# A change to a kernel

A Trainium2 kernel in raw Bass. Each change is traced through the code before it is run; then its result is given, and at the end why.

## The inputs

From the reference program:

~~~python
kernel_name = 'mk_macaron_d1_jaxref_r8_4f45bb'
~~~

The reference program's inputs, by name, type and shape:

~~~text
L0_attn_x: float32 [8, 1024, 128]
L0_attn_time_decay: float32 [128]
L0_attn_time_first: float32 [128]
L0_attn_time_mix_k: float32 [1, 1, 128]
L0_attn_time_mix_v: float32 [1, 1, 128]
L0_attn_time_mix_r: float32 [1, 1, 128]
L0_attn_Wk: float32 [128, 128]
L0_attn_Wv: float32 [128, 128]
L0_attn_Wr: float32 [128, 128]
L0_attn_Wo: float32 [128, 128]
L0_ffn_Wq: float32 [128, 512]
L0_ffn_Wkv: float32 [128, 1024]
L0_ffn_Ws: float32 [128, 8]
L0_ffn_Wo: float32 [8, 64, 128]
L0_ffn_bo: float32 [8, 128]
~~~

## The kernel

This version passes the check below. Parts that the changes do not touch are left out, as marked.

~~~python
from contextlib import ExitStack
import concourse.bass as bass
from concourse import mybir
F32 = mybir.dt.float32
F32R = mybir.dt.float32r
BF16 = mybir.dt.bfloat16
I32 = mybir.dt.int32
U32 = mybir.dt.uint32
ALU = mybir.AluOpType
ACT = mybir.ActivationFunctionType
AX = mybir.AxisListType
P = 128
NB, T, C = 8, 1024, 128
NT = T // P
H, DH, TOPK = 8, 64, 3
NS = (TOPK * T + H * (P - 1)) // P
SLOTS = NS * P
EPS = 1e-5
NEG_INF = -1e38
SCALE = DH ** -0.5
GATE_CHAIN, WKV_CHAIN = 46, 7
WORK = 6336
AHEAD, SCORED, BEHIND = 3, 2, 2
STATS_STEP, LN_STEP, TURN_STEP, LOGIT_STEP, RANK_STEP, KEY_STEP = 4, 8, 8, 9, 15, NS - SCORED
VALUE_TILES = {-3: (0, 1, 2), -2: (3, 4, 5), -1: (6, 7)}
class Chain:
    def __init__(self, eng, sem, start, passed=None):
        self.eng, self.sem, self.start, self.passed, self.n = eng, sem, start, passed, 0
    def done(self, ins):
        self.n += 1
        ins.then_inc(self.sem, 1)
    def wait(self):
        self.eng.wait_ge(self.sem, self.start + self.n)
        if self.passed is not None:
            self.eng.sem_inc(self.passed, 1)
    def link(self, ins):
        self.done(ins)
        self.wait()
class Tile:
    def __init__(self, t, least, half):
        self.t, self.least, self.par, self.same = t, least, least % 2, half
    def live(self):
        return 0 <= self.least < NS
class Step:
    def __init__(self, s, i=None):
        self.s, self.i = s, i
    def tile(self, c):
        t = self.s + c
        if self.i is None:
            return Tile(t, t, t // 2)
        return Tile(self.i * 2 + t, t, self.i + t // 2)
def pipeline(eng, step, between):
    s = -AHEAD
    for stop, looped in ((10, 0), (14, 1), (16, 0), (26, 1), (NS + BEHIND, 0)):
        if looped:
            with eng.Fori(0, (stop - s) // 2) as i:
                for par in range(2):
                    step(Step(s + par, i))
            s = stop
        while s < stop:
            between(s)
            step(Step(s))
            s += 1
def build(nc, x_in, time_decay, time_first, mix_k, mix_v, mix_r, rk_w, rv_w, rr_w, ro_w,
          q_w, kv_w, s_w, o_w, o_b, out):
    ctx = ExitStack()
    with ctx:
        def sb(name, shape, dt=F32):
            return ctx.enter_context(nc.sbuf_tensor(name, shape, dt))
        def sem(name):
            return ctx.enter_context(nc.semaphore(name))
        x_slots = nc.dram_tensor("x_slots", (2 * SLOTS, C), F32, kind="Internal").ap()
        y_slots = nc.dram_tensor("y_slots", (2 * SLOTS, C), F32, kind="Internal").ap()
        x = sb("x", [P, NB * T])
        with ExitStack() as early:
            def lent(name, n):
                return early.enter_context(nc.sbuf_tensor(name, [P, n], F32))
# ... lines 78 to 85 left out
        V = sb("V", [P, H, NT, 2, DH], F32R)
        xn = sb("xn", [P, NT * C])
# ... lines 88 to 93 left out
        GT = sb("GT", [P, H, C])
        wv = sb("wv", [P, H * DH])
        wo = sb("wo", [P, H * C])
        bias = sb("bias", [NT * H, T])
        gT = sb("gT", [NT * H, P])
# ... lines 99 to 110 left out
        stats = sb("stats", [P, NT, 6])
        mv = sb("mv", [P, NT, 2])
        rstd = sb("rstd", [P, 2, NT])
# ... lines 114 to 129 left out
        at = 0
        def take(*shape):
            nonlocal at
            n = 1
            for d in shape:
                n *= d
            names = "abc"[:len(shape)]
            v = work[:, at:at + n]
            at += n
            if len(shape) > 1:
                v = v.rearrange(f"p ({' '.join(names)}) -> p {' '.join(names)}", **dict(zip(names, shape)))
            return v
# ... lines 142 to 148 left out
        y_sb = take(2, C)
        assert at <= work.shape[1], at
        at = 0
        wq_raw, wk_raw = take(512), take(512)
        wqT, wkT = take(H, C)[0:DH], take(H, C)[0:DH]
        zeros = take(C)
        rw_raw = take(4, C)
        ones_f, ones_h, iota_f = take(P), take(H, H), take(32 * H // 4 * 4)
        iota_i = iota_f.bitcast(I32)
        assert at <= work.shape[1]
        S = ctx.enter_context(nc.psum_tensor("S", [P, 2, T], F32))
        TP = ctx.enter_context(nc.psum_tensor("TP", [P, T], F32))
        OB = ctx.enter_context(nc.psum_tensor("OB", [P, 512], F32))
        MB = ctx.enter_context(nc.psum_tensor("MB", [P, 512], F32))
        xT_ps, y_ps, gT_ps = MB[:, 0:128], MB[:, 128:256], MB[0:NT * H, 256:384]
        logit_ps, rank_ps, count_ps = MB[:, 384:448], MB[:, 384:448], MB[:, 448:456]
        o_ps = OB[:, 0:2 * P]
        loaded, x_loaded, zeroed, consts, pool_setup = sem("loaded"), sem("x_loaded"), sem("zeroed"), sem("consts"), sem("pool_setup")
        w_turned, w_copied = sem("w_turned"), sem("w_copied")
        g_made, g_copied = sem("g_made"), sem("g_copied")
        cols_made, bias_made = sem("cols_made"), sem("bias_made")
        stats_made, mv_made, rstd_made, xn_made = sem("stats_made"), sem("mv_made"), sem("rstd_made"), sem("xn_made")
        xn_turned, xT_made = sem("xn_turned"), sem("xT_made")
        logits_made, eg_made, eg1_made, sg_made = sem("logits_made"), sem("eg_made"), sem("eg1_made"), sem("sg_made")
        mask_made, rank_made, rank_copied = sem("mask_made"), sem("rank_made"), sem("rank_copied")
        slots_made, scattered = sem("slots_made"), sem("scattered")
        a_made, a_hi_made, a_lo_made = sem("a_made"), sem("a_hi_made"), sem("a_lo_made")
        v_made, v_hi_made, v_lo_made = sem("v_made"), sem("v_hi_made"), sem("v_lo_made")
        xs_loaded = [sem(f"xs_loaded{i}") for i in range(2)]
        xs_turned, xs_hi_made, xs_lo_made = sem("xs_turned"), sem("xs_hi_made"), sem("xs_lo_made")
        s_made, max_made, p_made = sem("s_made"), sem("max_made"), sem("p_made")
        p_turned, pT_hi_made, pT_lo_made = sem("p_turned"), sem("pT_hi_made"), sem("pT_lo_made")
        v_now_made, o_made, rden_made, oT_made = sem("v_now_made"), sem("o_made"), sem("rden_made"), sem("oT_made")
        oT_half, y_made, y_copied = sem("oT_half"), sem("y_made"), sem("y_copied")
        dense_made, gT_turned, gT_made, b_made, b_added = (sem("dense_made"), sem("gT_turned"), sem("gT_made"),
                                                           sem("b_made"), sem("b_added"))
        y_stored = [sem(f"y_stored{i}") for i in range(2)]
        y_gathered, ffn_done = [sem(f"y_gathered{j}") for j in range(TOPK)], sem("ffn_done")
# ... lines 187 to 194 left out
        passed = sem("passed")
        NCONST = 13
        NLOAD = 1 + 6 + 4 + 5
        NDMA = TOPK * NT * 16
        COMBINE = 8
        block = ctx.enter_context(nc.Block())
        V_all = V[:, :, :, :, :].rearrange("p h n a d -> p (h n a d)")
        def head_on(eng, b, t):
            return nc.values_load(head_of[0:1, bass.ds((b % 2) * 32 + t, 1)], engines=[eng.engine], min_val=0, max_val=H - 1,
                                  skip_runtime_bounds_check_because="it counts the heads that start no later than the "
                                  "tile, less one: head 0 always does, and there are H")
        def key_heads(s):
            return range(2 * (s - KEY_STEP), 2 * (s - KEY_STEP) + 2)
        def runs(eng, layer, run):
            with eng.Fori(0, NB - 1) as b:
                run(b, b + layer * NB, True)
            run(NB - 1, NB - 1 + layer * NB, False)
        @block.sync
        def _(sp):
            def load_x(b, sem):
                sp.dma_start(x[:, b * T:(b + 1) * T].rearrange("p (n c) -> p n c", c=C),
                             x_in[b].rearrange("(n p) c -> p n c", p=P)).then_inc(sem, 16)
# ... lines 217 to 225 left out
            for n in range(NT):
                sp.dma_start(bias[n * H:(n + 1) * H, n * C:(n + 1) * C], o_b).then_inc(bias_made, 16)
            for i, w in enumerate((rk_w, rv_w, rr_w, ro_w)):
                sp.dma_start(rw_raw[:, i, :], w).then_inc(loaded, 16)
# ... lines 230 to 234 left out
            for half in (x_slots[0:SLOTS], x_slots[SLOTS:2 * SLOTS], y_slots[SLOTS:2 * SLOTS]):
                sp.dma_start(half.rearrange("(n p) c -> p n c", p=P),
                             zeros.unsqueeze(1).broadcast_to([P, NS, C])).then_inc(zeroed, 16)
            for b in range(1, NB):
                load_x(b, x_loaded)
            def load(b, f, a):
                first = (b % 2) * SLOTS
                sp.dma_start(xs[:, a.par, :], x_slots[bass.ds(first + a.t * P, P), :]).then_inc(xs_loaded[a.par], 16)
            def load_first_two(b, f):
                sp.wait_ge(scattered, (f + 1) * NDMA)
                for t in range(2):
                    load(b, f, Tile(t, t, 0))
            def run(b, f, more):
                def step(st):
                    a = st.tile(AHEAD + 1)
                    if a.least >= 2 and a.live():
                        sp.wait_ge(xs_turned, f * NS + a.t - 1)
                        load(b, f, a)
                    if more and st.s == NS:
                        sp.wait_ge(xs_turned, f * NS + NS)
                        load_first_two(b + 1, f + 1)
                    y = st.tile(-BEHIND)
                    if y.live():
                        sp.wait_ge(y_copied, f * NS + y.t + 1)
                        sp.dma_start(y_slots[bass.ds((b % 2) * SLOTS + y.t * P, P), :], y_sb[:, y.par, :]).then_inc(y_stored[y.par], 16)
                pipeline(sp, step, lambda s: None)
            for layer in range(2):
# ... lines 262 to 265 left out
        def _(pool):
# ... lines 267 to 285 left out
            def root(r):
                pool.wait_ge(mv_made, r + 1)
                pool.sem_inc(passed, 1)
                pool.tensor_scalar(rstd[:, 0, :], mv[:, :, 1], EPS, None, ALU.add).then_inc(pow_chain, 1)
                pool.wait_ge(pow_chain, r + 1)
                pool.tensor_tensor(rstd[:, 1, :], rstd[:, 0, :], powr[:, :], ALU.pow).then_inc(rstd_made, 1)
            def gates(b, f, first=False):
                ch = Chain(pool, gate_chain, f * GATE_CHAIN, passed)
                low = lower[:, :, :].unsqueeze(1).broadcast_to([P, NT, H, H])
                def total(src, tmp, dst):
                    ch.link(pool.tensor_tensor(tmp[..., 0:4], src[..., 0:4], src[..., 4:8], ALU.add))
                    ch.link(pool.tensor_tensor(tmp[..., 0:2], tmp[..., 0:2], tmp[..., 2:4], ALU.add))
                    ch.link(pool.tensor_tensor(dst, tmp[..., 0:1], tmp[..., 1:2], ALU.add))
                def by_head(i):
                    return small[:, i, :].rearrange("p (n h) -> p n h", h=H)
# ... lines 301 to 318 left out
                ch.link(pool.tensor_scalar(half, sg, 0.5, None, ALU.mult))
                pool.tensor_tensor(dense_w, mask, half, ALU.mult).then_inc(dense_made, 1)
                pool.tensor_copy(mask_b[:, :, :], mask).then_inc(mask_made, 1)
                ch.link(pool.tensor_tensor(c1, mask.unsqueeze(2).broadcast_to([P, NT, H, H]), low, ALU.mult))
# ... lines 323 to 356 left out
                total(pick, tmp, slot_f[:, :, :].unsqueeze(3))
                pool.tensor_scalar(slot_next[:, :, :], slot_f[:, :, :], flip[:, 0:1], None, ALU.add).then_inc(slots_made, 1)
                pool.wait_ge(slots_made, f + 1)
                pool.sem_inc(passed, 1)
# ... lines 361 to 363 left out
                for j in range(TOPK):
                    for n in range(NT):
                        pool.indirect_dma_start(
                            out=x_slots, out_offset=bass.IndirectOffsetOnAxis(ap=slot_next[:, j, n:n + 1], axis=0),
                            in_=xn[:, n * C:(n + 1) * C], in_offset=None).then_inc(scattered, 16)
                ch.link(pool.tensor_tensor(pick, sel, half.unsqueeze(1).broadcast_to(each), ALU.mult))
                total(pick, tmp, gate_next[:, :, :].unsqueeze(3))
                assert ch.n == GATE_CHAIN, ch.n
            def turn_over(f):
                ch = Chain(pool, add_chain, f * COMBINE)
                ch.done(pool.tensor_copy(slot_now[:, :, :], slot_next[:, :, :]))
                ch.link(pool.tensor_copy(gate_now[:, :, :], gate_next[:, :, :]))
            def gather(f, j):
                for n in range(NT):
                    pool.indirect_dma_start(
                        out=y_got[:, j % 2, n * C:(n + 1) * C], out_offset=None, in_=y_slots,
                        in_offset=bass.IndirectOffsetOnAxis(ap=slot_now[:, j, n:n + 1], axis=0)).then_inc(y_gathered[j], 16)
            def gather_two(f):
                pool.wait_ge(y_stored[0], (f + 1) * (16 * 16))
                pool.wait_ge(y_stored[1], (f + 1) * (15 * 16))
                pool.sem_inc(passed, 1)
                gather(f, 0)
                gather(f, 1)
            def combine(b, f):
                xb = x[:, bass.ds(b * T, T)]
                ch = Chain(pool, add_chain, f * COMBINE + 2, passed)
                pool.wait_ge(b_added, f + 1)
                for j in range(TOPK):
                    y = y_got[:, j % 2, :].rearrange("p (n c) -> p n c", c=C)
                    pool.wait_ge(y_gathered[j], (f + 1) * (NT * 16))
                    g = gate_now[:, j, :].unsqueeze(2).broadcast_to([P, NT, C])
                    ch.link(pool.tensor_tensor(y, y, g, ALU.mult))
                    ch.link(pool.tensor_tensor(xb, xb, y_got[:, j % 2, :], ALU.add))
                    if j + 2 < TOPK:
                        pool.sem_inc(passed, 1)
                        gather(f, j + 2)
                assert ch.n == COMBINE - 2
                pool.sem_inc(ffn_done, 1)
            def ffn(layer):
                f0 = layer * NB
                if layer == 0:
                    root(0)
                gates(0, f0, layer == 0)
                turn_over(f0)
                def run(b, f, more):
                    if more:
                        root(f + (layer * NB + 1))
                        gates(b + 1, f + 1)
                    elif layer == 0:
                        return
                    gather_two(f)
                    combine(b, f)
                    if layer == 1:
                        xb = x[:, bass.ds(b * T, T)]
                        pool.dma_start(out[bass.ds(b, 1)].rearrange("o (n p) c -> p (o n) c", p=P),
                                       xb.rearrange("p (n c) -> p n c", c=C)).then_inc(stored, 16)
                    if more:
                        turn_over(f + 1)
                runs(pool, layer, run)
            pool.wait_ge(g_copied, 1)
            ffn(0)
            def time_mix(b):
                root(b + (NB + 1))
                pool.wait_ge(p_scanned, b + 1)
                pool.tensor_tensor(new_w[:, :], k[:, :], pp[:, 1:1 + T], ALU.subtract).then_inc(arg_made_p, 1)
                pool.wait_ge(p_out_made, b + 1)
                pool.tensor_tensor(old_u[:, :], pp[:, 0:T], p_out[:, :], ALU.subtract).then_inc(arg_made_p, 1)
                pool.wait_ge(exp_made, b * 4 + 2)
                pool.tensor_tensor(kv_w_new[:, :], new_w[:, :], v[:, :], ALU.mult).then_inc(kv_made, 1)
                pool.wait_ge(exp_made, b * 4 + 4)
                pool.tensor_tensor(kv_u_new[:, :], new_u[:, :], v[:, :], ALU.mult).then_inc(kv_made, 1)
            root(NB)
            gather_two(NB - 1)
# ... lines 437 to 443 left out
        def _(act):
            act.wait_ge(w_turned, 1)
            act.activation(wqT.rearrange("p h c -> p (h c)"), S[0:DH, 0, :], ACT.Copy).then_inc(w_copied, 1)
            act.activation(wkT.rearrange("p h c -> p (h c)"), S[0:DH, 1, :], ACT.Copy).then_inc(w_copied, 1)
            act.activation(rw_T[:, :, :].rearrange("p a b -> p (a b)"), TP[:, 0:512], ACT.Copy).then_inc(w_copied, 1)
            act.wait_ge(g_made, 1)
            act.activation(GT[:, :, :].rearrange("p h c -> p (h c)"), S[:, 0, :], ACT.Copy, scale=SCALE).then_inc(g_copied, 1)
            act.wait_ge(loaded, 16 * NLOAD)
            act.activation(cols[:, 5:6], cols[:, 0:1], ACT.Exp).then_inc(cols_made, 1)
            def transpose_out(r):
                act.wait_ge(xn_turned, r + 1)
                act.activation(xT[:, 1:1 + T], TP[:, :], ACT.Copy).then_inc(xT_made, 1)
            def gate_exp(f):
                act.wait_ge(logits_made, f + 1)
                act.activation(eg, logit_ps, ACT.Exp, scale=-1.0).then_inc(eg_made, 1)
            def rank_copy(f):
                act.wait_ge(rank_made, f + 1)
                act.activation(ranks_sb[:, :], MB[:, 384:456], ACT.Copy).then_inc(rank_copied, 1)
            def keys(f, heads):
                for h in heads:
                    act.wait_ge(a_made, f * H + (h + 1))
                    act.activation(A_hi[:, h * T:(h + 1) * T], S[:, h % 2, :], ACT.Copy).then_inc(a_hi_made, 1)
            def values(f, tiles):
                for n in tiles:
                    act.wait_ge(v_made, f * NT + (n + 1))
                    act.activation(V[:, :, n, 0, :], TP[:, (n % 2) * 512:(n % 2) * 512 + 512].rearrange("p (h d) -> p h d", h=H),
                                   ACT.Copy).then_inc(v_hi_made, 1)
            def weights_turned_out(f):
                act.wait_ge(gT_turned, f + 1)
                act.activation(gT[:, :], gT_ps, ACT.Copy).then_inc(gT_made, 1)
            def run(layer, b, f, more):
                act.wait_ge(slots_made, f + 1)
                act.sem_inc(passed, 1)
                def step(st):
                    a, e, p, y = (st.tile(c) for c in (AHEAD, 1, 0, -BEHIND))
                    if more and st.s > KEY_STEP:
                        keys(f + 1, key_heads(st.s - 1))
                    if p.live():
                        for i in range(2):
                            act.wait_ge(p_turned, (f * NS + p.t) * 2 + (i + 1))
                            if p.least >= 2:
                                act.wait_ge(o_made, f * NS + p.t - 1)
                            act.activation(pT_hi[:, p.par, i * 512:(i + 1) * 512], TP[:, i * 512:(i + 1) * 512],
                                           ACT.Copy).then_inc(pT_hi_made, 1)
                    if e.live():
                        act.wait_ge(max_made, f * NS + e.t + 1)
                        if e.least >= 2:
                            act.wait_ge(p_turned, (f * NS + e.t) * 2 - 2)
                        act.activation(probs[:, e.par, :], S[:, e.par, :], ACT.Exp, bias=mx[:, e.par:e.par + 1],
                                       accum_out=den[:, bass.ds(e.t, 1)]).then_inc(p_made, 1)
                    if y.live():
                        act.wait_ge(y_made, f * NS + y.t + 1)
                        act.wait_ge(rden_made, f * NS + y.t + 1)
                        if a.live():
                            act.wait_ge(xs_turned, f * NS + a.t + 1)
                        if more and st.s == LOGIT_STEP:
                            gate_exp(f + 1)
                        if more and st.s == RANK_STEP:
                            rank_copy(f + 1)
                            weights_turned_out(f + 1)
                        if y.least >= 2:
                            act.wait_ge(y_stored[y.par], (f * (16 - y.par) + y.same) * 16)
                        act.activation(y_sb[:, y.par, :], y_ps, ACT.Copy, scale=rden[:, y.par:y.par + 1]).then_inc(y_copied, 1)
                    if a.live():
                        act.wait_ge(xs_turned, f * NS + a.t + 1)
                        if a.least >= 2:
                            act.wait_ge(s_made, f * NS + a.t - 1)
                        act.activation(xs_hi[:, a.par, :], xT_ps, ACT.Copy).then_inc(xs_hi_made, 1)
                    if p.live():
                        in_V = act.snap(head_on(act, b, p.t) * (NT * 2 * DH))
                        act.activation(V_now[:, p.par, :], V_all[:, bass.ds(in_V, NT * 2 * DH)].bitcast(F32),
                                       ACT.Copy).then_inc(v_now_made, 1)
                    if more and st.s == TURN_STEP:
                        transpose_out(f + (layer * NB + 1))
                    if st.s in VALUE_TILES:
                        values(f, VALUE_TILES[st.s])
                pipeline(act, step, lambda s: None)
                if more:
                    keys(f + 1, key_heads(NS + BEHIND - 1))
            def ffn(layer):
                f0 = layer * NB
                if layer == 0:
                    transpose_out(0)
                    gate_exp(0)
                rank_copy(f0)
                weights_turned_out(f0)
                keys(f0, range(H))
                runs(act, layer, lambda b, f, more: run(layer, b, f, more))
            ffn(0)
            def front(b):
                act.wait_ge(xn_turned, b + (NB + 1))
                act.activation(xT[:, 1:1 + 512], OB[:, :], ACT.Copy)
                act.activation(xT[:, 513:1 + T], MB[:, :], ACT.Copy).then_inc(xT_made, 1)
            def copy_kvr(b, first):
                act.wait_ge(kvr_made, b * 3 + 1)
                act.activation(k[:, :], S[:, 0, :], ACT.Copy).then_inc(kvr_copied, 1)
                act.wait_ge(kvr_made, b * 3 + 2)
                if not first:
                    act.wait_ge(kv_made, b * 2)
                act.activation(v[:, :], S[:, 1, :], ACT.Copy).then_inc(kvr_copied, 1)
                act.wait_ge(kvr_made, b * 3 + 3)
                if not first:
                    act.wait_ge(div_made, b + 0)
                act.activation(e_r[:, :], TP[:, :], ACT.Exp, scale=-1.0).then_inc(kvr_copied, 1)
            def time_mix(b, more):
                for to, made, n in ((old_w, arg_made, 1), (new_w, arg_made_p, 1), (new_u, arg_made, 2), (old_u, arg_made_p, 2)):
                    act.wait_ge(made, b * 2 + n)
                    act.activation(to[:, :], to[:, :], ACT.Exp).then_inc(exp_made, 1)
                front(b + 1)
                if more:
                    copy_kvr(b + 1, False)
                else:
                    gate_exp(NB)
# ... lines 557 to 563 left out
        def _(dve):
            dve.memset(bias[:, :], 0.0).then_inc(bias_made, 1)
            dve.wait_ge(cols_made, 1)
            dve.wait_ge(consts, NCONST)
            dve.tensor_scalar(cols[:, 5:6], cols[:, 5:6], -1.0, None, ALU.mult).then_inc(cols_made, 1)
            dve.wait_ge(cols_made, 2)
            def norm_stats(b, r):
                for n in range(NT):
                    ins = dve.bn_stats(stats[:, n, :], x[:, bass.ds(b * T + n * C, C)])
                ins.then_inc(stats_made, 1)
                dve.wait_ge(stats_made, r + 1)
                dve.sem_inc(passed, 1)
                for n in range(NT):
                    ins = dve.bn_aggr(mv[:, n, :], stats[:, n, :])
                ins.then_inc(mv_made, 1)
            def norm_apply(b, r):
                dve.wait_ge(rstd_made, r + 1)
                for n in range(NT):
                    ins = dve.tensor_scalar(xn[:, n * C:(n + 1) * C], x[:, bass.ds(b * T + n * C, C)],
                                            mv[:, n, 0:1], rstd[:, 1, n:n + 1], ALU.subtract, ALU.mult)
                ins.then_inc(xn_made, 1)
            def gate_scores(f):
                dve.wait_ge(eg_made, f + 1)
                dve.tensor_scalar(eg, eg, 1.0, None, ALU.add).then_inc(eg1_made, 1)
                dve.wait_ge(eg1_made, f + 1)
                dve.reciprocal(sg.rearrange("p n h -> p (n h)"), eg).then_inc(sg_made, 1)
            def keys(f, heads):
                for h in heads:
                    dve.wait_ge(a_hi_made, f * H + (h + 1))
                    dve.tensor_tensor(A_lo[:, h * T:(h + 1) * T], S[:, h % 2, :],
                                      A_hi[:, h * T:(h + 1) * T].bitcast(F32), ALU.subtract).then_inc(a_lo_made, 1)
            def values(f, tiles):
                for n in tiles:
                    dve.wait_ge(v_hi_made, f * NT + (n + 1))
                    dve.tensor_tensor(V[:, :, n, 1, :], TP[:, (n % 2) * 512:(n % 2) * 512 + 512].rearrange("p (h d) -> p h d", h=H),
                                      V[:, :, n, 0, :].bitcast(F32), ALU.subtract).then_inc(v_lo_made, 1)
            def add_bias(b, f):
                dve.wait_ge(b_made, f + 1)
                xb = x[:, bass.ds(b * T, T)]
                dve.tensor_tensor(xb, TP[:, :], xb, ALU.add).then_inc(b_added, 1)
            def run(layer, b, f, more):
                def step(st):
                    o = st.tile(-BEHIND)
                    if o.live():
                        dve.wait_ge(p_made, f * NS + o.t + 1)
                        if o.least >= 2:
                            dve.wait_ge(y_copied, f * NS + o.t - 1)
                        dve.reciprocal(rden[:, o.par:o.par + 1], den[:, bass.ds(o.t, 1)]).then_inc(rden_made, 1)
                        dve.wait_ge(o_made, f * NS + o.t + 1)
                        dve.tensor_copy(oT[:, o.par, :], o_ps[:, 0:P]).then_inc(oT_half, 1)
                        dve.wait_ge(oT_half, f * NS + o.t + 1)
                        dve.tensor_tensor(oT[:, o.par, :], o_ps[:, P:2 * P], oT[:, o.par, :], ALU.add).then_inc(oT_made, 1)
                    if more and st.s > KEY_STEP:
                        keys(f + 1, key_heads(st.s - 1))
                    p = st.tile(0)
                    if p.live():
                        for i in range(2):
                            part = slice(i * 512, (i + 1) * 512)
                            dve.wait_ge(pT_hi_made, (f * NS + p.t) * 2 + (i + 1))
                            dve.tensor_tensor(pT_lo[:, p.par, part], TP[:, part], pT_hi[:, p.par, part].bitcast(F32),
                                              ALU.subtract).then_inc(pT_lo_made, 1)
                    m = st.tile(SCORED)
                    if m.live():
                        dve.wait_ge(s_made, f * NS + m.t + 1)
                        dve.tensor_reduce(mx[:, m.par:m.par + 1], S[:, m.par, :], AX.X, ALU.max, negate=True).then_inc(max_made, 1)
                    a = st.tile(AHEAD)
                    if a.live():
                        dve.wait_ge(xs_hi_made, f * NS + a.t + 1)
                        dve.tensor_tensor(xs_lo[:, a.par, :], xT_ps, xs_hi[:, a.par, :].bitcast(F32),
                                          ALU.subtract).then_inc(xs_lo_made, 1)
                    if more and st.s == LOGIT_STEP:
                        gate_scores(f + 1)
                    if more and st.s == RANK_STEP:
                        add_bias(b + 1, f + 1)
                    if st.s in VALUE_TILES:
                        values(f, VALUE_TILES[st.s])
                def between(s):
                    if more and s == STATS_STEP:
                        norm_stats(b + 1, f + (layer * NB + 1))
                    if more and s == LN_STEP:
                        dve.wait_ge(scattered, (f + 1) * NDMA)
                        norm_apply(b + 1, f + (layer * NB + 1))
                pipeline(dve, step, between)
                if more:
                    keys(f + 1, key_heads(NS + BEHIND - 1))
            def ffn(layer):
                if layer == 0:
                    norm_stats(0, 0)
                    norm_apply(0, 0)
                    gate_scores(0)
                add_bias(0, layer * NB)
                keys(layer * NB, range(H))
                dve.wait_ge(x_loaded, 16 * (NB - 1))
                runs(dve, layer, lambda b, f, more: run(layer, b, f, more))
            def mix_weights():
                for i in range(3):
                    now, last = w_now[:, i * C:(i + 1) * C], w_last[:, i * C:(i + 1) * C]
                    dve.tensor_scalar(now, rw_T[:, i, :], cols[:, 2 + i:3 + i], None, ALU.mult).then_inc(mix_made, 1)
                    dve.wait_ge(mix_made, 2 * i + 1)
                    dve.tensor_tensor(last, rw_T[:, i, :], now, ALU.subtract).then_inc(mix_made, 1)
                dve.memset(pp[:, 0:1], NEG_INF).then_inc(mix_made, 1)
                dve.memset(aa[:, 0:1], 0.0).then_inc(mix_made, 1)
                dve.memset(bb[:, 0:1], 0.0).then_inc(mix_made, 1)
                dve.wait_ge(mix_made, 9)
            def add_out(b):
                dve.wait_ge(ro_made, b + 1)
                for i, bank in enumerate((OB, MB)):
                    xb = x[:, bass.ds(b * T + i * 512, 512)]
                    ins = dve.tensor_tensor(xb, bank[:, :], xb, ALU.add)
                ins.then_inc(wkv_done, 1)
            def time_mix(b, first, more):
# ... lines 675 to 679 left out
                dve.wait_ge(kvr_copied, b * 3 + 1)
                dve.tensor_tensor_scan(p_new, w.broadcast_to([P, T]), k[:, :], NEG_INF, ALU.add, ALU.max).then_inc(p_scanned, 1)
                dve.wait_ge(p_scanned, b + 1)
                dve.scalar_tensor_tensor(out=old_w[:, :], in0=p_old, scalar=w, in1=p_new,
                                         op0=ALU.add, op1=ALU.subtract).then_inc(arg_made, 1)
                dve.scalar_tensor_tensor(out=p_out[:, :], in0=k[:, :], scalar=u, in1=p_old,
                                         op0=ALU.add, op1=ALU.max).then_inc(p_out_made, 1)
                dve.wait_ge(p_out_made, b + 1)
                dve.scalar_tensor_tensor(out=new_u[:, :], in0=k[:, :], scalar=u, in1=p_out[:, :],
                                         op0=ALU.add, op1=ALU.subtract).then_inc(arg_made, 1)
                if not first:
                    add_out(b - 1)
# ... lines 692 to 694 left out
                dve.wait_ge(kv_made, b * 2 + 1)
                ch.link(dve.tensor_tensor_scan(aa[:, 1:1 + T], old_w[:, :], kv_w_new[:, :], 0.0, ALU.mult, ALU.add))
                dve.wait_ge(exp_made, b * 4 + 4)
                ch.link(dve.tensor_tensor(bb[:, 0:T], old_u[:, :], bb[:, 0:T], ALU.mult))
                ch.done(dve.tensor_tensor(aa[:, 0:T], old_u[:, :], aa[:, 0:T], ALU.mult))
                ch.link(dve.tensor_tensor(den_u[:, :], bb[:, 0:T], new_u[:, :], ALU.add))
                dve.wait_ge(kvr_copied, b * 3 + 3)
                dve.scalar_tensor_tensor(out=p_out[:, :], in0=e_r[:, :], scalar=1.0, in1=den_u[:, :],
                                         op0=ALU.add, op1=ALU.mult).then_inc(div_made, 1)
                dve.wait_ge(kv_made, b * 2 + 2)
                ch.done(dve.tensor_tensor(kv_u_new[:, :], aa[:, 0:T], kv_u_new[:, :], ALU.add))
                dve.wait_ge(div_made, b + 1)
                if not more:
                    gate_scores(NB)
                ch.link(dve.reciprocal(p_out[:, :], p_out[:, :]))
                assert ch.n == WKV_CHAIN, ch.n
                dve.tensor_tensor(rw[:, :], kv_u_new[:, :], p_out[:, :], ALU.mult).then_inc(rw_made, 1)
            dve.wait_ge(cols_made, 2)
            dve.wait_ge(loaded, 16 * NLOAD)
            dve.wait_ge(g_copied, 1)
            ffn(0)
            dve.wait_ge(ffn_done, NB - 1)
            mix_weights()
            norm_stats(0, NB)
            norm_apply(0, NB)
            time_mix(0, True, True)
            dve.wait_ge(ffn_done, NB)
            with dve.Fori(1, NB - 1) as b:
                time_mix(b, False, True)
            time_mix(NB - 1, False, False)
            add_out(NB - 1)
            ffn(1)
        @block.tensor
        def _(pe):
# ... lines 729 to 739 left out
            ins.then_inc(g_made, 1)
            pe.wait_ge(g_copied, 1)
            pe.wait_ge(bias_made, 1 + NT * 16)
            def turn(r):
                pe.wait_ge(xn_made, r + 1)
                for n in range(NT):
                    ins = pe.transpose(TP[:, n * P:(n + 1) * P], xn[:, n * C:(n + 1) * C], ident[:, :])
                ins.then_inc(xn_turned, 1)
            def xT_tile(n):
                return xT[:, 1 + n * P:1 + (n + 1) * P]
            def logits(f):
                for n in range(NT):
                    ins = pe.matmul(logit_ps[:, n * H:(n + 1) * H], xT_tile(n), ws[:, :], start=True, stop=True)
                ins.then_inc(logits_made, 1)
            def ranks(f):
                pe.wait_ge(dense_made, f + 1)
                pe.sem_inc(passed, 1)
                pe.transpose(gT_ps, dense[:, :], ident[:, :]).then_inc(gT_turned, 1)
                pe.wait_ge(mask_made, f + 1)
                m = mask_b[:, :, :].rearrange("p n h -> p (n h)")
                pe.matmul(rank_ps, tri[:, :], m, start=True, stop=False, skip_group_check=True)
                for d in range(1, NT):
                    pe.matmul(rank_ps[:, d * H:NT * H], ones[:, :], m[:, 0:(NT - d) * H], start=False,
                              stop=(d == NT - 1), skip_group_check=True)
                for n in range(NT):
                    ins = pe.matmul(count_ps, ones[:, :], mask_b[:, n, :], start=(n == 0), stop=(n == NT - 1))
                ins.then_inc(rank_made, 1)
            def biases(f):
                pe.wait_ge(gT_made, f + 1)
                for i in range(2):
                    ins = pe.matmul(TP[:, i * 512:(i + 1) * 512], gT[:, :], bias[:, i * 512:(i + 1) * 512], start=True, stop=True)
                ins.then_inc(b_made, 1)
            def keys(f, heads):
                for h in heads:
                    if h >= 2:
                        pe.wait_ge(a_lo_made, f * H + (h - 1))
                    for i in range(2):
                        ins = pe.matmul(S[:, h % 2, i * 512:(i + 1) * 512], GT[:, h, :],
                                        xT[:, 1 + i * 512:1 + (i + 1) * 512], start=True, stop=True)
                    ins.then_inc(a_made, 1)
            def values(f, tiles):
                for n in tiles:
                    if n >= 2:
                        pe.wait_ge(v_lo_made, f * NT + (n - 1))
                    pe.matmul(TP[:, (n % 2) * 512:(n % 2) * 512 + 512], xT_tile(n), wv[:, :],
                              start=True, stop=True).then_inc(v_made, 1)
            def run(layer, b, f, more):
                r = f + (layer * NB + 1)
                pe.wait_ge(slots_made, f + 1)
                pe.sem_inc(passed, 1)
                def step(st):
                    a, q, p, o, y = (st.tile(c) for c in (AHEAD, SCORED, 0, -1, -BEHIND))
                    if p.live():
                        pe.wait_ge(p_made, f * NS + p.t + 1)
                        if more and st.s == TURN_STEP + 1:
                            pe.wait_ge(xT_made, r + 1)
                        if more and st.s == RANK_STEP + 1:
                            pe.wait_ge(b_added, f + 2)
                        for i in range(2):
                            if p.least >= 1:
                                pe.wait_ge(pT_lo_made, (f * NS + p.t) * 2 + (i - 1))
                            else:
                                pe.wait_ge(v_lo_made, (f + 1) * NT)
                            for n in range(4 * i, 4 * i + 4):
                                ins = pe.transpose(TP[:, n * P:(n + 1) * P], probs[:, p.par, n * P:(n + 1) * P], ident[:, :])
                            ins.then_inc(p_turned, 1)
                    if q.live():
                        in_A = pe.snap(head_on(pe, b, q.t) * T)
                    if q.live():
# ... lines 809 to 813 left out
                        for n, (xx, A) in enumerate(((xs_hi, A_hi), (xs_lo, A_hi), (xs_hi, A_lo))):
                            for i in range(2):
                                ins = pe.matmul(S[:, q.par, i * 512:(i + 1) * 512], xx[:, q.par, :],
                                                A[:, bass.ds(in_A + i * 512, 512)], start=(n == 0), stop=(n == 2))
                        ins.then_inc(s_made, 1)
                    if y.live():
                        in_wo = pe.snap(head_on(pe, b, y.t) * C)
                    if y.live():
                        pe.wait_ge(oT_made, f * NS + y.t + 1)
                        if y.least >= 1:
                            pe.wait_ge(y_copied, f * NS + y.t)
                    if a.least >= 1 and a.least <= NS:
                        pe.wait_ge(xs_lo_made, f * NS + a.t)
                    if more and st.s == LOGIT_STEP:
                        logits(f + 1)
                    if more and st.s == RANK_STEP:
                        ranks(f + 1)
                    if y.live():
                        pe.matmul(y_ps, oT[:, y.par, :], wo[:, bass.ds(in_wo, C)], start=True, stop=True).then_inc(y_made, 1)
                    if a.live():
                        pe.wait_ge(xs_loaded[a.par], (f * (16 - a.par) + a.same + 1) * 16)
                        pe.transpose(xT_ps, xs[:, a.par, :], ident[:, :]).then_inc(xs_turned, 1)
                    if o.live():
                        pe.wait_ge(pT_lo_made, (f * NS + o.t) * 2 + 2)
                        pe.wait_ge(v_now_made, f * NS + o.t + 1)
                        if o.least >= 1:
                            pe.wait_ge(oT_made, f * NS + o.t)
                        for n in range(NT):
                            ins = pe.matmul(o_ps, V_now[:, o.par, n * 2 * DH:(n + 1) * 2 * DH], pT[:, o.par, :, n * P:(n + 1) * P],
                                            start=(n == 0), stop=(n == NT - 1))
                        ins.then_inc(o_made, 1)
                    if st.s in VALUE_TILES:
                        values(f, VALUE_TILES[st.s])
                    if more and st.s >= KEY_STEP:
                        pe.wait_ge(p_made, (f + 1) * NS)
                        keys(f + 1, key_heads(st.s))
                    if more and st.s == RANK_STEP:
                        pe.wait_ge(pT_lo_made, (f * NS + (RANK_STEP + 1)) * 2)
                        biases(f + 1)
                    if more and st.s == TURN_STEP:
                        pe.wait_ge(pT_lo_made, (f * NS + (TURN_STEP + 1)) * 2)
                        turn(r)
                pipeline(pe, step, lambda s: None)
                pe.wait_ge(y_copied, (f + 1) * NS)
            def ffn(layer):
                f0, r0 = layer * NB, 2 * layer * NB
                if layer == 0:
                    turn(r0)
                    pe.wait_ge(xT_made, r0 + 1)
                    logits(f0)
                    pe.wait_ge(eg_made, f0 + 1)
                ranks(f0)
                pe.wait_ge(rank_copied, f0 + 1)
                biases(f0)
                pe.wait_ge(b_added, f0 + 1)
                keys(f0, range(H))
                runs(pe, layer, lambda b, f, more: run(layer, b, f, more))
            ffn(0)
            def turn_apart(b):
                pe.wait_ge(xn_made, b + (NB + 1))
                for n in range(NT):
                    bank = (OB, MB)[n // 4]
                    ins = pe.transpose(bank[:, (n % 4) * P:(n % 4 + 1) * P], xn[:, n * C:(n + 1) * C], ident[:, :])
                ins.then_inc(xn_turned, 1)
                pe.wait_ge(xT_made, b + (NB + 1))
            def front(b, first):
                turn_apart(b)
                for i, dst in enumerate((S[:, 0, :], S[:, 1, :], TP[:, :])):
                    if not first:
                        pe.wait_ge(kvr_copied, b * 3 + (i - 2))
                    for c in range(2):
                        pe.matmul(dst[:, c * 512:(c + 1) * 512], w_now[:, i * C:(i + 1) * C],
                                  xT[:, 1 + c * 512:1 + (c + 1) * 512], start=True, stop=False)
                        ins = pe.matmul(dst[:, c * 512:(c + 1) * 512], w_last[:, i * C:(i + 1) * C],
                                        xT[:, c * 512:(c + 1) * 512], start=False, stop=True)
                    ins.then_inc(kvr_made, 1)
            def out_rows(b):
                pe.wait_ge(rw_made, b + 1)
                for n in range(NT):
                    bank = (OB, MB)[n // 4]
                    ins = pe.matmul(bank[:, (n % 4) * C:(n % 4 + 1) * C], rw[:, n * P:(n + 1) * P], rw_T[:, 3, :],
                                    start=True, stop=True)
                ins.then_inc(ro_made, 1)
# ... lines 897 to 907 left out
_INS = ['L0_attn_x', 'L0_attn_time_decay', 'L0_attn_time_first', 'L0_attn_time_mix_k', 'L0_attn_time_mix_v',
        'L0_attn_time_mix_r', 'L0_attn_Wk', 'L0_attn_Wv', 'L0_attn_Wr', 'L0_attn_Wo', 'L0_ffn_Wq', 'L0_ffn_Wkv',
        'L0_ffn_Ws', 'L0_ffn_Wo', 'L0_ffn_bo']
_OUTS = [((8, 1024, 128), 'float32')]
def kernel(**inputs):
# ... lines 913 to 918 left out
    for name in _INS:
        a = _np.ascontiguousarray(inputs[name])
        arrays[f"in_{name}_dram"] = a
        args.append(nc.dram_tensor(f"in_{name}_dram", a.shape, _mybir.dt.from_np(a.dtype), kind="ExternalInput").ap())
    for i, (shape, dtype) in enumerate(_OUTS):
        dt = _mybir.dt.from_np(_np.dtype(dtype))
        args.append(nc.dram_tensor(f"out_{i}_dram", shape, dt, kind="ExternalOutput").ap())
# ... lines 926 to 930 left out
~~~

## The check

Each version is built for the chip and then run in the instruction-level simulator with its race detector on. The run must end, and the outputs must be finite and agree with the reference within bounds. A version can fail by a data race, a semaphore race, a deadlock, NaN or inf, wrong values, a read of memory that it has not written, or a refusal by the build. The simulator fills memory that was never written with NaN and refuses most reads of bytes that still belong to an earlier tile.

## Change 1, to the kernel above

~~~diff
--- before.py
+++ after.py
@@ -21,7 +21,7 @@
 GATE_CHAIN, WKV_CHAIN = 46, 7
 WORK = 6336
 AHEAD, SCORED, BEHIND = 3, 2, 2
-STATS_STEP, LN_STEP, TURN_STEP, LOGIT_STEP, RANK_STEP, KEY_STEP = 4, 8, 8, 9, 15, NS - SCORED
+TURN_STEP, LOGIT_STEP, RANK_STEP, BIAS_STEP, KEY_STEP = 8, 9, 15, 16, NS - SCORED
 VALUE_TILES = {-3: (0, 1, 2), -2: (3, 4, 5), -1: (6, 7)}
 class Chain:
     def __init__(self, eng, sem, start, passed=None):
@@ -51,7 +51,7 @@
         return Tile(self.i * 2 + t, t, self.i + t // 2)
 def pipeline(eng, step, between):
     s = -AHEAD
-    for stop, looped in ((10, 0), (14, 1), (16, 0), (26, 1), (NS + BEHIND, 0)):
+    for stop, looped in ((10, 0), (14, 1), (16, 0), (24, 1), (NS + BEHIND, 0)):
         if looped:
             with eng.Fori(0, (stop - s) // 2) as i:
                 for par in range(2):
@@ -160,7 +160,7 @@
         TP = ctx.enter_context(nc.psum_tensor("TP", [P, T], F32))
         OB = ctx.enter_context(nc.psum_tensor("OB", [P, 512], F32))
         MB = ctx.enter_context(nc.psum_tensor("MB", [P, 512], F32))
-        xT_ps, y_ps, gT_ps = MB[:, 0:128], MB[:, 128:256], MB[0:NT * H, 256:384]
+        xT_ps, y_ps, gT_ps, b_ps = MB[:, 0:128], MB[:, 128:256], MB[0:NT * H, 256:384], MB[:, 256:384]
         logit_ps, rank_ps, count_ps = MB[:, 384:448], MB[:, 384:448], MB[:, 448:456]
         o_ps = OB[:, 0:2 * P]
         loaded, x_loaded, zeroed, consts, pool_setup = sem("loaded"), sem("x_loaded"), sem("zeroed"), sem("consts"), sem("pool_setup")
@@ -168,7 +168,7 @@
         g_made, g_copied = sem("g_made"), sem("g_copied")
         cols_made, bias_made = sem("cols_made"), sem("bias_made")
         stats_made, mv_made, rstd_made, xn_made = sem("stats_made"), sem("mv_made"), sem("rstd_made"), sem("xn_made")
-        xn_turned, xT_made = sem("xn_turned"), sem("xT_made")
+        centred, xn_turned, xT_made = sem("centred"), sem("xn_turned"), sem("xT_made")
         logits_made, eg_made, eg1_made, sg_made = sem("logits_made"), sem("eg_made"), sem("eg1_made"), sem("sg_made")
         mask_made, rank_made, rank_copied = sem("mask_made"), sem("rank_made"), sem("rank_copied")
         slots_made, scattered = sem("slots_made"), sem("scattered")
@@ -387,7 +387,7 @@
             def combine(b, f):
                 xb = x[:, bass.ds(b * T, T)]
                 ch = Chain(pool, add_chain, f * COMBINE + 2, passed)
-                pool.wait_ge(b_added, f + 1)
+                pool.wait_ge(b_added, (f + 1) * NT)
                 for j in range(TOPK):
                     y = y_got[:, j % 2, :].rearrange("p (n c) -> p n c", c=C)
                     pool.wait_ge(y_gathered[j], (f + 1) * (NT * 16))
@@ -408,6 +408,16 @@
                 def run(b, f, more):
                     if more:
                         root(f + (layer * NB + 1))
+                        pool.wait_ge(scattered, (f + 1) * NDMA)
+                        pool.sem_inc(passed, 1)
+                        normed = xn[:, :].rearrange("p (n c) -> p n c", c=C)
+                        pool.tensor_tensor(normed, x[:, bass.ds((b + 1) * T, T)].rearrange("p (n c) -> p n c", c=C),
+                                           mv[:, :, 0:1].broadcast_to([P, NT, C]), ALU.subtract).then_inc(centred, 1)
+                        pool.wait_ge(centred, f + (1 - layer))
+                        pool.wait_ge(rstd_made, f + (layer * NB + 2))
+                        pool.sem_inc(passed, 1)
+                        pool.tensor_tensor(normed, normed, rstd[:, 1, :].unsqueeze(2).broadcast_to([P, NT, C]),
+                                           ALU.mult).then_inc(xn_made, 1)
                         gates(b + 1, f + 1)
                     elif layer == 0:
                         return
@@ -576,6 +586,18 @@
                 for n in range(NT):
                     ins = dve.bn_aggr(mv[:, n, :], stats[:, n, :])
                 ins.then_inc(mv_made, 1)
+            def norm_stats_step(b, r, s):
+                n = s + AHEAD
+                if n < NT:
+                    ins = dve.bn_stats(stats[:, n, :], x[:, bass.ds(b * T + n * C, C)])
+                    if n == NT - 1:
+                        ins.then_inc(stats_made, 1)
+                elif n == NT:
+                    dve.wait_ge(stats_made, r + 1)
+                    dve.sem_inc(passed, 1)
+                    for m in range(NT):
+                        ins = dve.bn_aggr(mv[:, m, :], stats[:, m, :])
+                    ins.then_inc(mv_made, 1)
             def norm_apply(b, r):
                 dve.wait_ge(rstd_made, r + 1)
                 for n in range(NT):
@@ -597,10 +619,10 @@
                     dve.wait_ge(v_hi_made, f * NT + (n + 1))
                     dve.tensor_tensor(V[:, :, n, 1, :], TP[:, (n % 2) * 512:(n % 2) * 512 + 512].rearrange("p (h d) -> p h d", h=H),
                                       V[:, :, n, 0, :].bitcast(F32), ALU.subtract).then_inc(v_lo_made, 1)
-            def add_bias(b, f):
-                dve.wait_ge(b_made, f + 1)
+            def add_bias(b, layer):
+                dve.wait_ge(b_made, layer + 1)
                 xb = x[:, bass.ds(b * T, T)]
-                dve.tensor_tensor(xb, TP[:, :], xb, ALU.add).then_inc(b_added, 1)
+                dve.tensor_tensor(xb, TP[:, :], xb, ALU.add).then_inc(b_added, NT)
             def run(layer, b, f, more):
                 def step(st):
                     o = st.tile(-BEHIND)
@@ -629,20 +651,18 @@
                     a = st.tile(AHEAD)
                     if a.live():
                         dve.wait_ge(xs_hi_made, f * NS + a.t + 1)
+                        if more and BIAS_STEP <= st.s < BIAS_STEP + NT:
+                            at = (b + 1) * T + (st.tile(-BIAS_STEP).t) * C
+                            dve.tensor_tensor(x[:, bass.ds(at, C)], b_ps, x[:, bass.ds(at, C)], ALU.add).then_inc(b_added, 1)
                         dve.tensor_tensor(xs_lo[:, a.par, :], xT_ps, xs_hi[:, a.par, :].bitcast(F32),
                                           ALU.subtract).then_inc(xs_lo_made, 1)
                     if more and st.s == LOGIT_STEP:
                         gate_scores(f + 1)
-                    if more and st.s == RANK_STEP:
-                        add_bias(b + 1, f + 1)
                     if st.s in VALUE_TILES:
                         values(f, VALUE_TILES[st.s])
                 def between(s):
-                    if more and s == STATS_STEP:
-                        norm_stats(b + 1, f + (layer * NB + 1))
-                    if more and s == LN_STEP:
-                        dve.wait_ge(scattered, (f + 1) * NDMA)
-                        norm_apply(b + 1, f + (layer * NB + 1))
+                    if more:
+                        norm_stats_step(b + 1, f + (layer * NB + 1), s)
                 pipeline(dve, step, between)
                 if more:
                     keys(f + 1, key_heads(NS + BEHIND - 1))
@@ -651,7 +671,7 @@
                     norm_stats(0, 0)
                     norm_apply(0, 0)
                     gate_scores(0)
-                add_bias(0, layer * NB)
+                add_bias(0, layer)
                 keys(layer * NB, range(H))
                 dve.wait_ge(x_loaded, 16 * (NB - 1))
                 runs(dve, layer, lambda b, f, more: run(layer, b, f, more))
@@ -711,7 +731,6 @@
                 dve.tensor_tensor(rw[:, :], kv_u_new[:, :], p_out[:, :], ALU.mult).then_inc(rw_made, 1)
             dve.wait_ge(cols_made, 2)
             dve.wait_ge(loaded, 16 * NLOAD)
-            dve.wait_ge(g_copied, 1)
             ffn(0)
             dve.wait_ge(ffn_done, NB - 1)
             mix_weights()
@@ -793,8 +812,6 @@
                         pe.wait_ge(p_made, f * NS + p.t + 1)
                         if more and st.s == TURN_STEP + 1:
                             pe.wait_ge(xT_made, r + 1)
-                        if more and st.s == RANK_STEP + 1:
-                            pe.wait_ge(b_added, f + 2)
                         for i in range(2):
                             if p.least >= 1:
                                 pe.wait_ge(pT_lo_made, (f * NS + p.t) * 2 + (i - 1))
@@ -828,6 +845,10 @@
                         logits(f + 1)
                     if more and st.s == RANK_STEP:
                         ranks(f + 1)
+                    if more and BIAS_STEP <= st.s < BIAS_STEP + NT:
+                        if st.s == BIAS_STEP:
+                            pe.wait_ge(gT_made, f + 2)
+                        pe.matmul(b_ps, gT[:, :], bias[:, bass.ds((st.tile(-BIAS_STEP).t) * C, C)], start=True, stop=True)
                     if y.live():
                         pe.matmul(y_ps, oT[:, y.par, :], wo[:, bass.ds(in_wo, C)], start=True, stop=True).then_inc(y_made, 1)
                     if a.live():
@@ -847,9 +868,6 @@
                     if more and st.s >= KEY_STEP:
                         pe.wait_ge(p_made, (f + 1) * NS)
                         keys(f + 1, key_heads(st.s))
-                    if more and st.s == RANK_STEP:
-                        pe.wait_ge(pT_lo_made, (f * NS + (RANK_STEP + 1)) * 2)
-                        biases(f + 1)
                     if more and st.s == TURN_STEP:
                         pe.wait_ge(pT_lo_made, (f * NS + (TURN_STEP + 1)) * 2)
                         turn(r)
@@ -865,7 +883,7 @@
                 ranks(f0)
                 pe.wait_ge(rank_copied, f0 + 1)
                 biases(f0)
-                pe.wait_ge(b_added, f0 + 1)
+                pe.wait_ge(b_added, (f0 + 1) * NT)
                 keys(f0, range(H))
                 runs(pe, layer, lambda b, f, more: run(layer, b, f, more))
             ffn(0)
~~~

### Trace

1. Hunks in order.
- Constants: STATS_STEP and LN_STEP go, BIAS_STEP = 16 comes.
- `pipeline`: the second loop stops at 24 instead of 26.
- `b_ps = MB[:, 256:384]` is added, over the columns of `gT_ps`; semaphore `centred` is added.
- `combine` waits `b_added` for (f+1)*8.
- Pool `run`: after `root` it waits `scattered`, subtracts the mean into `xn`, waits `centred` and `rstd_made`, multiplies, and increments `xn_made`.
- DVE: `norm_stats_step` spreads the statistics. `add_bias` takes `layer` and adds NT. Eight small bias adds read `b_ps`. The step-15 `add_bias`, the steady `norm_apply` and its `scattered` wait go.
- DVE start: `wait_ge(g_copied, 1)` goes.
- PE: the step-16 `b_added` wait and the step-15 `biases` with its `pT_lo_made` wait go. Eight matmuls into `b_ps` come. The wait before `keys` becomes (f0+1)*8.

2. Loop structure. NS = (3072 + 1016)//128 = 31, KEY_STEP = 29. The pipeline unrolls -3..9, loops 10..13, unrolls 14..15, loops 16..23 (4 trips), and unrolls 24..32. In the last loop `st.s` is 16 or 17, so `BIAS_STEP <= st.s < BIAS_STEP + NT` holds in both halves of each trip: 8 steps. The loop at 10 has `st.s` 10 and 11, no match; from 24 on, no match. `st.tile(-BIAS_STEP).t` is `i * 2 + par`: 0,1 first, 4,5 on trip 2, 6,7 last. Every bias tile occurs once.

3. Bounds. On PE the offset ends at 7*128 + 128 = 1024, the width of `bias`. On DVE, b is at most 6 with `more`: 7*1024 + 896 + 128 = 8192, the width of `x`. The local `at` is assigned inside `step`, so it does not touch the outer one.

4. Operands. `gT` [64,128] against `bias` [64,128 columns] gives [128,128], matching `b_ps`. The DVE add has one PSUM input and one SBUF input, fp32. Column block n of `bias` holds the head rows of tile n, as the old 512-wide product used, so the values match.

5. Can `b_ps` overwrite `gT_ps` before ACT reads it? ACT copies `gT_ps` at step 15 and increments `gT_made` to f+2; PE waits for f+2 at `st.s == BIAS_STEP`, on every trip. `weights_turned_out(f0)` made the first count, so the number is right.

6. MB bank conflicts, at step 20. PE first waits `y_copied` f*31 + 18 and `xs_lo_made` f*31 + 23, so ACT's last y copy and DVE's tile-22 subtraction are complete. It then writes b_ps, y_ps and xT_ps. ACT reads y_ps only after `xs_turned` f*31 + 24, incremented by the last of those PE writes; matmuls complete in program order. ACT then reads xT_ps and increments `xs_hi_made`. DVE reads b_ps only after that count, then xT_ps, then increments `xs_lo_made`. ACT's next work is `V_now`, in SBUF. PE's next MB write, at step 21, waits for that `xs_lo_made`. DVE is strict FIFO, so the bias read is covered. Step 23 to 24 uses the same wait, and a.t reaches at most 26, so `a.live()` holds throughout. At step 15 the rank and gT copies precede ACT's xs_hi copy, so step 16 is covered too.

7. Accumulation bits. Each new matmul has start and stop. It clears bits over the MB bank in written quadrants, but the rank and count groups are closed before it and PE runs in order. No open partial sum is lost.

8. TP after the removals. `biases` no longer writes TP in `run`, so only the first-of-layer use remains; there `add_bias` waits `b_made` layer+1 (one `biases` per layer), and PE waits `b_added`. The step-16 probability transposes have the usual `pT_lo_made` waits.

9. `b_added` counts. Layer 0: 8, then 7*8, giving 64. Layer 1: 72 after its first, and PE waits (8+1)*8 = 72. `combine` f=0 needs 8, f=7 needs 64, f=15 needs 128: all reached. The increment of 8 comes from one vector instruction. The Trainium skill's overview says that compute semaphores increment by 1. Is 8 refused? No printed check of the builder refuses it; this stays open as a small risk.

10. Normalisation on Pool. `root` waits `mv_made` r+1, so mv and, through DVE's own x reads, x[b+1] are settled. `rstd_made` is awaited at f + layer*8 + 2 = r+1. `centred`: layer 0 awaits 1..7; layer 1 with f = 8 awaits 8, f = 14 awaits 14. Seven increments per layer reach those exactly. `mv[:, :, 0:1]` and the unsqueezed `rstd` broadcast to [128,8,128]. All operands are SBUF, each core in its own partitions, and the dependent multiply has a wait.

11. Is `xn` free? `scattered` (f+1)*384 covers the scatter of gates(f). PE's earlier `turn` read precedes `xn_turned`, xT, logits, `sg_made` and hence the earlier gates. The new `xn` reaches PE through `xn_made`.

12. `xn_made` now has two incrementing engines. DVE's r=0 increment precedes its r=1 `mv_made`, which Pool waits for. DVE's r=8 follows PE's turn of Pool's r=7, through later steps of the run. For r=16 the lines of time_mix are partly left out, but DVE's r=17 `mv_made` comes after it in DVE order.

13. Statistics. `between` gets -3..9, so n = 0..7 at s = -3..4, and n = 8 at s = 5 aggregates. Layer 0 follows the `x_loaded` wait; layer 1 follows `add_out(NB - 1)`. Rewriting `mv` at s=5 of the next run comes after Pool's centring read, since `xn_made` gated PE steps 8 and 9 before it. `stats` is DVE only.

14. Does a bias add overtake Pool's read of x[b+1]? The adds follow `gT_made` f+2, which follows `dense_made`, issued by Pool after `centred` was awaited. Pool's `combine` works on x[b] and awaits that tile's own count.

15. Waits removed with DVE's blocks. Its `scattered` wait protected `xn`. The next DVE write, `norm_apply(0, NB)`, follows run 7, whose xs loads by SP waited for 8*384. Without `g_copied`, DVE early writes only `stats` and `mv`, separate allocations; `norm_apply(0, 0)` still waits `rstd_made`, which Pool makes after its own `g_copied` wait. The reads of x[0] follow `loaded`, whose full list is partly left out.

16. Deadlock? In run f Pool waits for DVE step 5, then feeds PE step 8. DVE steps up to 5 need nothing from Pool's new block. `gates` then needs DVE step 9, after PE step 9; dense_made feeds step 15. `gather_two` waits for the end of the run, and combine's count came one run earlier. No cycle appears.

17. Weighing. No race, count fault or stale read appears on the printed lines. The riskiest new access is DVE's `b_ps` read in the shared MB bank, closed by `dve.wait_ge(xs_hi_made, f * NS + a.t + 1)` before it and PE's `pe.wait_ge(xs_lo_made, f * NS + a.t)` after it. What remains is the increment of 8 and the left-out lines. The forecast is a pass.

Verdict before the run: it passes the check (chance of passing: 83 in 100).

### Result

The version passed the check.

## Why change 1 passed

A near version deadlocked:

~~~text
DeadlockException: Deadlock detected!
simulate(): machine quiescent with 48 timeline(s) still parked — deadlock:
  core 0 I-14405: parked on SemWait { wait: SyncWait { sync_type: semaphore, id: 155, ant_name: Some("b_added"), wait_mode: sem_ge_imm, wait_value: Some(72), wait_reg: None }, receive_overhead_ns: 29 }
  core 0 I-18358: parked on SemWait { wait: SyncWait { sync_type: semaphore, id: 135, ant_name: Some("xs_turned"), wait_mode: sem_ge_reg, wait_value: None, wait_reg: Some("SP_tmp_758") }, receive_overhead_ns: 0 }
[cut]
~~~

From that version to this one:

~~~diff
--- before.py
+++ after.py
@@ -620,6 +620,6 @@
                     dve.tensor_tensor(V[:, :, n, 1, :], TP[:, (n % 2) * 512:(n % 2) * 512 + 512].rearrange("p (h d) -> p h d", h=H),
                                       V[:, :, n, 0, :].bitcast(F32), ALU.subtract).then_inc(v_lo_made, 1)
-            def add_bias(b, f):
-                dve.wait_ge(b_made, f + 1)
+            def add_bias(b, layer):
+                dve.wait_ge(b_made, layer + 1)
                 xb = x[:, bass.ds(b * T, T)]
                 dve.tensor_tensor(xb, TP[:, :], xb, ALU.add).then_inc(b_added, NT)
@@ -672,5 +672,5 @@
                     norm_apply(0, 0)
                     gate_scores(0)
-                add_bias(0, layer * NB)
+                add_bias(0, layer)
                 keys(layer * NB, range(H))
                 dve.wait_ge(x_loaded, 16 * (NB - 1))
~~~

The change stops calling `biases` for every later layer step. Inside `run` each tile now goes through `b_ps` and never touches `b_made`. Only `biases(f0)` in PE's `ffn` increments `b_made`, so it reaches 1 in layer 0 and 2 in layer 1. DVE must therefore count calls per layer: `dve.wait_ge(b_made, layer + 1)` asks for 1, then 2.

The near version passes `layer * NB` and waits for `f + 1`. In layer 0 that is also 1, so the first half runs. In layer 1 it is 9, and `b_made` stops at 2. DVE parks before `.then_inc(b_added, NT)`, leaving `b_added` at 8 + 7*8 = 64.

The message shows a wait on `b_added` for 72. That is `pe.wait_ge(b_added, (f0 + 1) * NT)` with f0 = 8, likely instruction I-14405, since the value is an immediate. PE then never reaches layer 1's `xs` transposes, and SP parks on `xs_turned`.

The deciding rule comes from the code: a wait's value must be reachable by the increments that remain. The shared bank MB is the other delicate place. DVE's wait on `xs_hi_made` before reading `b_ps`, and PE's wait on `xs_lo_made` before writing again, keep it ordered.

The trace in hindsight. The forecast was right. Step 8 closed the place where the near version hangs: one `biases` call per layer against `b_made` layer + 1. Step 9 supplied the counts 64 and 72; the message shows the wait for 72, and the 64 follows from the code. The counts in steps 2, 6 and 10 hold when recomputed.



Step 9's doubt about an increment of 8 is settled for the build and the simulator only. The Trainium skill's overview gives 1 for compute semaphores, and nothing was run on a chip. Steps 12 and 15 rested partly on left-out lines; the pass shows no fault there in the simulator.

To carry over. When a change moves a semaphore's increments out of a repeated step and leaves one per layer, recount every wait on it for the second layer as well, since the first layer's value can agree under both formulas.
